# A change to a kernel

A Trainium2 kernel in raw Bass. Each change is traced through the code before it is run; then its result is given, and at the end why.

## The kernel

This version passes the check below. Parts that the changes do not touch are left out, as marked.

~~~python
from contextlib import ExitStack
import concourse.bass as bass
from concourse import mybir
F32 = mybir.dt.float32
F32R = mybir.dt.float32r
I32 = mybir.dt.int32
U32 = mybir.dt.uint32
ALU = mybir.AluOpType
ACT = mybir.ActivationFunctionType
P = 128
QUADS = 4
QS = P // QUADS
HALF = 2 * P
BANK = 512
BANKS = 5
SELECTED = 10
SPAN = 8
RING = 5
TILE_SLOTS = 2
ID_SLOTS = 10
STAGE_OF = [0, 1, 2, 1, 2, 0, 1, 0, 1, 0]
def table_chunks(rows):
    chunks = -(-rows // P)
    while rows % chunks:
        chunks += 1
    return rows // chunks, chunks
def dlrm_tower(nc, bottom, ids, sel_ids, gather_tables, select_tables, w_top1, b_top1, w_top2, b_top2, w_top3, out):
    B, D = bottom.shape
    NGA, NSEL = len(gather_tables), len(select_tables)
    NF = NGA + NSEL
    HALVES = B // HALF
    TILES = 2 * HALVES
    PAIRS = NF * (NF - 1) // 2
    H1, H2 = w_top1.shape[1], w_top2.shape[1]
    M1, M2 = H1 // P, H2 // P
    QN = HALF // QUADS
    assert D == P and w_top1.shape[0] == D + PAIRS + D and NF < QS and M1 == 4 and M2 == 2
    NG = NF - 1
    PAIR_ROWS = [min(P, PAIRS - a) for a in range(0, PAIRS, P)]
    CH = len(PAIR_ROWS)
    X_ORDER = [CH] + list(reversed(range(CH)))
    ONES = -(-PAIR_ROWS[-1] // QS) * QS
    X_ROWS = PAIR_ROWS[:-1] + [ONES + 1, D]
    PACKS = []
# ... lines 45 to 51 left out
    PACKS_OF = [len([pack for pack in PACKS if pack[3] == c]) for c in range(CH)]
    POOL_PACKS = PACKS[5::6]
    SP_PACKS, ACT_PACKS = [[pack for pack in PACKS if pack not in POOL_PACKS][n::2] for n in range(2)]
    POOL_PACKS_OF = [len([pack for pack in POOL_PACKS if pack[3] == c]) for c in range(CH)]
    assert CH == 3
    NGR = -(-NGA // 4)
    GROUPS = [list(range(g * NGA // NGR, (g + 1) * NGA // NGR)) for g in range(NGR)]
    shapes = sorted({t.shape[0] for t in select_tables})
    FOURS = []
    for rows in shapes:
        of_shape = [i for i in range(NSEL) if select_tables[i].shape[0] == rows]
        FOURS += [(of_shape[a:a + 4],) + table_chunks(rows) for a in range(0, len(of_shape), 4)]
    K = FOURS[0][1]
    assert all(k == K for _, k, _ in FOURS) and all(four[-1] - four[0] == len(four) - 1 for four, _, _ in FOURS)
    CHUNKS = [table_chunks(t.shape[0])[1] for t in select_tables]
    CHUNK_AT = [sum(CHUNKS[:i]) for i in range(NSEL)]
    TWOS = [(four[a:a + 2], k, chunks) for four, k, chunks in FOURS for a in range(0, len(four), 2)]
    TWOS = TWOS[:1] + TWOS[-1:] + TWOS[1:-2] + [([i], k, chunks) for four, k, chunks in TWOS[-2:-1] for i in four]
    TABLE_ORDER = [i for two, _, _ in TWOS for i in two]
    PIECES = [(n, a, min(BANK // D, CHUNKS[i] - a)) for n, i in enumerate(TABLE_ORDER) for a in range(0, CHUNKS[i], BANK // D)]
    SPLIT_BY = [len([1 for x, _, _ in PIECES if x <= n]) for n in range(NSEL)]
    PIECES_OF = [[p for p, (n, _, _) in enumerate(PIECES) if TABLE_ORDER[n] in two] for two, _, _ in TWOS]
    SETS = [TWOS] + [FOURS] * (HALVES - 1)
    ONEHOTS = [[(j, c) for j, (_, _, chunks) in enumerate(sets) for c in range(chunks)] for sets in SETS]
    OH_AT = [sum(len(one) for one in ONEHOTS[:h]) for h in range(HALVES + 1)]
    ROW_IDS = sorted({c for _, _, c in FOURS})
    ROW_AT = {c: sum(x for x in ROW_IDS if x < c) for c in ROW_IDS}
    GRAMS = P // QUADS // SPAN
    TWO = QUADS // 2
    SIDE = P // 2
    ROWS = SIDE + TWO * NF
    COLS = TWO * NG
    def rows_behind(h, j):
        if h:
            return range(NGR) if j == max(0, len(FOURS) - 2) else range(0)
        return range(j - 1, NGR if j == len(TWOS) - 1 else j) if 0 < j <= NGR else range(0)
    def bottom_behind(h):
        return max(0, len(FOURS) - 2) if h else len(TWOS) - 1
    assert len(TWOS) - 1 <= NGR
    SET_START = [four[0] for four, _, _ in TWOS]
    use, fill, used, upto = {}, {}, [0] * BANKS, {}
    def take(*key):
        n = use["next"] = use.get("next", -1) + 1
        use[key] = (n % BANKS, used[n % BANKS])
        used[n % BANKS] += 1
        if key[0] != "select":
            fill[key] = len(fill) + 1
    def take_mlp(h, *layers):
        for layer in layers:
            for m in range({"mlp1": 2, "mlp2": M2, "mlp3": 1}[layer]):
                take(layer, h, m)
# ... lines 103 to 128 left out
    grams = nc.dram_tensor("grams", [TILES, QUADS, NF, NG, QS], F32, kind="Internal").ap()
    with ExitStack() as ctx:
        def sb(name, shape, dt=F32):
            return ctx.enter_context(nc.sbuf_tensor(name, shape, dt))
        def sem(name):
            return ctx.enter_context(nc.semaphore(name))
        ident = sb("ident", [P, P])
# ... lines 136 to 139 left out
        tab_hi = sb("tab_hi", [P, sum(CHUNKS), D], F32R)
        tab_lo = sb("tab_lo", [P, sum(CHUNKS), D], F32R)
        emb = sb("emb", [P, TILE_SLOTS, NGA, D])
        embT = sb("embT", [P, 2, P, NF])
        inter = sb("inter", [P, COLS, QS])
        misc = sb("misc", [P, (CH + 1) * HALF])
        x_hi = sb("x_hi", [P, M1 + 2, HALF], F32R)
        x_lo = sb("x_lo", [P, M1 + 2, HALF], F32R)
        w1_hi = sb("w1_hi", [P, CH + 1, H1], F32R)
        w1_lo = sb("w1_lo", [P, CH + 1, H1], F32R)
        w2_hi = sb("w2_hi", [P, M1, H2], F32R)
        w2_lo = sb("w2_lo", [P, M1, H2], F32R)
        small = sb("small", [P, 2 * M2])
        w3, b2 = small[:, 0:M2], small[:, M2:2 * M2]
        h2 = sb("h2", [P, M2, HALF])
        y = row_id[:, 0:TILES].bitcast(F32)
        y_rows = misc[0:TILES, CH * HALF:CH * HALF + P]
        packed = misc[:, 0:CH * HALF].rearrange("p (c n) -> p c n", c=CH)
        bot = misc[:, CH * HALF:(CH + 1) * HALF].rearrange("p (b d) -> p b d", d=D)
        PAIRS_AT, ODD_AT, H1_AT = 2, M1 + 1, [3, 4, 1, 2]
        stage = [misc, inter[:, :, :].rearrange("p c n -> p (c n)"), emb[:, 1, :, :].rearrange("p f d -> p (f d)")]
        assert max(CHUNKS) * D <= min(COLS * QS, NGA * D) and D * (HALF // P) == HALF and CH == 3 and len(TABLE_ORDER) == len(STAGE_OF)
        assert all(CHUNKS[i] * D <= (CH + 1) * HALF for n, i in enumerate(TABLE_ORDER) if STAGE_OF[n] == 0)
        wide = [packed[:, 0:2, :].rearrange("p c n -> p (c n)"), h2[:, :, :].rearrange("p m n -> p (m n)")]
        W1_ORDER = [2, 0, 1]
        W1_WIDE = [0, 1, 1]
        w2_raw = [wide[1 - half].rearrange("p (c n) -> p c n", n=H2) for half in range(2)]
        ident_hi = tab_lo[0:K, CHUNK_AT[TABLE_ORDER[-1]] + CHUNKS[TABLE_ORDER[-1]] - 1, 0:K]
        assert K <= D
        work = ctx.enter_context(nc.psum_tensor("work", [P, BANKS, BANK], F32))
        row_idf = ctx.enter_context(nc.psum_tensor("row_idf", [P, sum(ROW_IDS)], F32))
        gram = ctx.enter_context(nc.psum_tensor("gram", [P, 2, SPAN, SIDE], F32))
        hi_banks = gram[:, :, :, :].rearrange("p n q c -> p n (q c)")
# ... lines 173 to 176 left out
        row_idf_ready = sem("row_idf_ready")
        ident_zeroed = sem("ident_zeroed")
        ident_ready = sem("ident_ready")
        gram_zeroed = sem("gram_zeroed")
        table_staged = [sem(f"table_staged_{i}") for i in range(1 + max(STAGE_OF))]
        table_hi = sem("table_hi")
        table_lo = sem("table_lo")
        ident_hi_ready = sem("ident_hi_ready")
        hi_copied = sem("hi_copied")
        w1_bot_loaded = sem("w1_bot_loaded")
        w1_loaded = [sem(f"w1_loaded_{c}") for c in range(CH)]
        w2_loaded = [sem(f"w2_loaded_{half}") for half in range(2)]
        w1_bot_summed = sem("w1_bot_summed")
        w1_hi_ready = sem("w1_hi_ready")
        w1_split = sem("w1_split")
        w1_padded = sem("w1_padded")
        ones_zeroed = sem("ones_zeroed")
        ones_ready = sem("ones_ready")
        w2_hi_ready = sem("w2_hi_ready")
        w2_split = sem("w2_split")
# ... lines 197 to 214 left out
        def bank(*key):
            return work[:, use[key][0], :]
        def is_filled(eng, *key):
            eng.wait_ge(filled, fill[key])
        def is_freed(eng, *key):
            eng.wait_ge(freed[use[key][0]], use[key][1] + 1)
        def freeing(*key):
            return freed[use[key][0]]
        def by_tile(*key):
            return bank(*key)[:, 0:HALF].rearrange("d (s t b) -> d t s b", s=QUADS, t=2)
        def load_packs(eng, t, packs, loaded):
            for f, g, n, c, k in packs:
                eng.dma_start(packed[k:k + n, c, t % 2 * P:(t % 2 + 1) * P].rearrange("k (s n) -> k s n", s=QUADS),
                              grams[t, :, f, g:g + n, :].rearrange("s k n -> k s n")).then_inc(loaded[c], 16)
        def load_packs_of_half(eng, h):
            both = grams[2 * h:2 * h + 2].rearrange("t s f g n -> (t s) f g n")
            for f, g, n, c, k in PACKS:
                eng.dma_start(packed[k:k + n, c, :].rearrange("k (s n) -> k s n", s=2 * QUADS),
                              both[:, f, g:g + n, :].rearrange("s k n -> k s n")).then_inc(packs_loaded[c], 16)
        @block.sync
        def _(sp):
            sp.dma_start(ids_all[:, 0:2, :], ids_v[:, 0:2, :]).then_inc(ids_loaded[0], 16)
            for n, i in enumerate(TABLE_ORDER):
                ahead = [x for x in range(n) if STAGE_OF[x] == STAGE_OF[n]]
                if ahead:
                    sp.wait_ge(table_lo, SPLIT_BY[ahead[-1]])
                k, chunks = table_chunks(select_tables[i].shape[0])
                for part in (slice(0, k // 16 * 16), slice(k // 16 * 16, k)):
                    sp.dma_start(stage[STAGE_OF[n]][part, 0:chunks * D],
                                 select_tables[i].rearrange("(p c) d -> p (c d)", c=chunks)[part, :]).then_inc(table_staged[STAGE_OF[n]], 16)
                if i in SET_START:
                    j = SET_START.index(i)
                    two = slice(i, i + len(TWOS[j][0]))
                    sp.dma_start(ids_bc[:, two, :], sel_ids[0][:, two, :].to_broadcast([P, len(TWOS[j][0]), HALF])).then_inc(ids_bc_first[j], 16)
                if n == 3:
                    sp.dma_start(ids_all[:, 2:, :], ids_v[:, 2:ID_SLOTS, :]).then_inc(ids_loaded[1], 16)
            sp.wait_ge(table_lo, len(PIECES))
            sp.dma_start(bot[:, :, :], bottom_v[0]).then_inc(bot_loaded, 16)
            sp.wait_ge(w1_padded, 1)
            sp.dma_start(wide[W1_WIDE[2]][ONES:ONES + 1, :], b_top1.rearrange("(o n) -> o n", o=1)).then_inc(w1_loaded[2], 16)
            for n, c in enumerate(W1_ORDER):
                if n:
                    sp.wait_ge(w1_split, n)
                sp.dma_start(wide[W1_WIDE[c]][0:PAIR_ROWS[c], :], w_top1[D + c * P:D + c * P + PAIR_ROWS[c], :]).then_inc(w1_loaded[c], 16)
            def load_w2(half):
                sp.wait_ge(w1_split, CH + 1 - half)
                sp.dma_start(w2_raw[half], w_top2.rearrange("(c p) n -> p c n", p=P)[:, half * 2:half * 2 + 2, :]).then_inc(w2_loaded[half], 16)
            load_w2(1)
            def store(t):
                sp.wait_ge(extracted, (t + 1) * GRAMS)
                for q in range(QUADS):
                    row, col = q // TWO * SIDE + q % TWO * NF, q % TWO * NG
                    sp.dma_start(grams[t, q, 1:NF, :, :], inter[row + 1:row + NF, col:col + NG, :]).then_inc(stored, 16)
                sp.wait_ge(stored, 16 * QUADS * (t + 1))
            for h in range(HALVES):
                if h + 1 < HALVES:
                    sp.wait_ge(onehot_ready, OH_AT[h + 1])
                    sp.dma_start(ids_bc[:, :, :], sel_ids[h + 1].to_broadcast([P, NSEL, HALF])).then_inc(ids_bc_loaded, 16)
                store(2 * h)
                if h == 0:
                    load_w2(0)
                if h + 1 == HALVES:
                    sp.wait_ge(packed_split, CH * h)
                    load_packs(sp, 2 * h, PACKS, packs_loaded)
# ... lines 279 to 287 left out
                else:
                    if h:
                        sp.wait_ge(packed_split, CH * h)
                    else:
                        sp.wait_ge(w2_split, 1)
                    load_packs_of_half(sp, h)
            is_freed(sp, "y", 0)
            sp.dma_start(out_v[0], y_rows[0:HALVES, :].rearrange("m (s b) -> m s b", s=QUADS)).then_inc(y_stored, 16)
            sp.wait_ge(y_stored, 32)
        @block.gpsimd
        def _(pool):
            for c in ROW_IDS:
                pool.iota(row_id[:, ROW_AT[c]:ROW_AT[c] + c], pattern=[[1, c]], base=0, channel_multiplier=c).then_inc(row_id_ready, 1)
            pool.wait_ge(ident_zeroed, 1)
            pool.affine_select(out=ident[:, :], in_=ident[:, :], compare_op=ALU.not_equal, fill=1.0,
                               base=0, pattern=[[-1, P]], channel_multiplier=1).then_inc(ident_ready, 1)
            pool.wait_ge(ids_loaded[0], 16)
            for t in range(TILES):
                if t == 1:
                    pool.wait_ge(table_lo, SPLIT_BY[max(n for n, to in enumerate(STAGE_OF) if to == 2)])
                if t == 2:
                    pool.wait_ge(ids_loaded[1], 16)
                if t == ID_SLOTS:
                    pool.wait_ge(ids_loaded[2], 16)
                for g, features in enumerate(GROUPS):
                    if t >= TILE_SLOTS:
                        is_filled(pool, "rows", t - TILE_SLOTS, g)
                    for f in features:
                        pool.indirect_dma_start(
                            out=emb[:, t % TILE_SLOTS, f, :], out_offset=None, in_=gather_tables[f],
                            in_offset=bass.IndirectOffsetOnAxis(ap=ids_all[:, t % ID_SLOTS, f:f + 1].bitcast(U32), axis=0),
                        ).then_inc(gathered[t % TILE_SLOTS][g], 16)
            pool.wait_ge(packed_split, CH * (HALVES - 1))
            pool.wait_ge(stored, 16 * QUADS * TILES)
            load_packs(pool, TILES - 1, POOL_PACKS, packs_pool)
        @block.tensor
        def _(pe):
            def take_bank(*key):
                b, n = use[key]
                if n:
                    pe.wait_ge(freed[b], n)
                return work[:, b, :]
            def copy_hi(pieces):
                for p in pieces:
                    n, a, count = PIECES[p]
                    at = CHUNK_AT[TABLE_ORDER[n]] + a
                    pe.wait_ge(table_hi, n + 1)
                    if p >= 2:
                        pe.wait_ge(table_lo, p - 1)
                    nc.tensor.matmul(hi_banks[0:K, p % 2, 0:count * D], ident_hi, tab_hi[0:K, at:at + count, :].rearrange("p c d -> p (c d)"),
                                     start=True, stop=True).then_inc(hi_copied, 1)
            def select(h, j):
                four, k, chunks = SETS[h][j]
                banks = [take_bank("select", h, j, b) for b in range(-(-len(four) // 2))]
                for c in range(chunks):
                    if h == 0 and c == chunks - 2 and j + 1 < len(TWOS):
                        copy_hi(PIECES_OF[j + 1][:2])
                    at = OH_AT[h] + ONEHOTS[h].index((j, c))
                    pe.wait_ge(onehot_ready, at + 1)
                    for i, f in enumerate(four):
                        if h == 0 and c == 0:
                            pe.wait_ge(table_lo, SPLIT_BY[TABLE_ORDER.index(f)])
                        out = banks[i // 2][:, i % 2 * HALF:(i % 2 + 1) * HALF]
                        for part in (tab_hi, tab_lo):
                            mm = nc.tensor.matmul(out, part[0:k, CHUNK_AT[f] + c, :], onehot[0:k, at % RING, i * HALF:(i + 1) * HALF],
                                                  start=(c == 0 and i % 2 == 0 and part is tab_hi),
                                                  stop=(c == chunks - 1 and part is tab_lo), skip_group_check=True)
                    mm.then_inc(onehot_used, 1)
            def rows(t, groups):
                for g in groups:
                    features = GROUPS[g]
                    pe.wait_ge(gathered[t % TILE_SLOTS][g], (t // TILE_SLOTS + 1) * 16 * len(features))
                    out = take_bank("rows", t, g)
                    for j, f in enumerate(features):
                        last = nc.tensor.transpose(out[:, j * P:(j + 1) * P], emb[:, t % TILE_SLOTS, f, :], ident[:, :])
                    last.then_inc(filled, 1)
            def products(t, us):
                for b, n in enumerate(upto["gram", t]):
                    pe.wait_ge(freed[b], n)
                for u in us:
                    n = t * GRAMS + u
                    if n == 0:
                        pe.wait_ge(gram_zeroed, 1)
                    if n >= 2:
                        pe.wait_ge(extracted, n - 1)
                    for q in range(SPAN):
                        a = (u * SPAN + q) * QUADS
# ... lines 375 to 379 left out
            def bottom_rows(h):
                pe.wait_ge(bot_loaded, (h + 1) * 16)
                out = take_bank("bottom", h)
                for b in range(HALF // P):
                    last = nc.tensor.transpose(out[:, b * P:(b + 1) * P], bot[:, b, :], ident[:, :])
                last.then_inc(filled, 1)
            def mlp1(h):
# ... lines 387 to 389 left out
                for n, c in enumerate(X_ORDER):
# ... lines 391 to 393 left out
                    else:
                        pe.wait_ge(packed_split, h * CH + n)
                    for m, out in enumerate(blocks):
                        cols = slice(m * P, (m + 1) * P)
# ... lines 398 to 402 left out
            def mlp2(h):
                if h == 0:
                    pe.wait_ge(weights_loaded, 16 * 2)
                    pe.wait_ge(w2_split, 2)
                for m in range(M2):
                    out = take_bank("mlp2", h, m)[:, 0:HALF]
                    for c in range(M1):
                        if m == 0:
                            is_freed(pe, "mlp1", h, c // 2)
                        cols, at = slice(m * P, (m + 1) * P), H1_AT[c]
                        nc.tensor.matmul(out, w2_hi[:, c, cols], x_hi[:, at, :], start=(c == 0), stop=False)
                        nc.tensor.matmul(out, w2_hi[:, c, cols], x_lo[:, at, :], start=False, stop=False)
                        last = nc.tensor.matmul(out, w2_lo[:, c, cols], x_hi[:, at, :], start=False, stop=(c == M1 - 1))
                    last.then_inc(filled, 1)
            def mlp3(h):
                out = take_bank("mlp3", h, 0)
                for c in range(M2):
                    is_freed(pe, "mlp2", h, c)
                    for t in range(HALF // P):
                        last = nc.tensor.matmul(out[:, t:t + 1], h2[:, c, t * P:(t + 1) * P], w3[:, c:c + 1],
                                                start=(c == 0 and t == 0), stop=(c == M2 - 1), skip_group_check=True)
                last.then_inc(filled, 1)
            pe.wait_ge(ident_ready, 1)
            pe.wait_ge(ident_hi_ready, 1)
            copy_hi(PIECES_OF[0])
            for h in range(HALVES):
                for j in range(len(SETS[h])):
                    select(h, j)
                    if h == 0 and j + 1 < len(TWOS):
                        copy_hi(PIECES_OF[j + 1][2:])
                    rows(2 * h, rows_behind(h, j))
                    if j == bottom_behind(h):
                        bottom_rows(h)
# ... lines 436 to 453 left out
            is_freed(pe, "mlp3", HALVES - 1, 0)
            nc.tensor.transpose(out[0:TILES, 0:P], y, ident[:, :]).then_inc(filled, 1)
        def rows_out(eng, copy, t, g):
            f, k = GROUPS[g][0], len(GROUPS[g])
            is_filled(eng, "rows", t, g)
            copy(embT[:, t % 2, :, f:f + k],
                 bank("rows", t, g)[:, 0:k * P].rearrange("d (f n) -> d n f", n=P)).then_inc(freeing("rows", t, g), 1)
        @block.vector
        def _(dve):
            dve.memset(ident[:, :], 0.0).then_inc(ident_zeroed, 1)
            dve.wait_ge(row_id_ready, len(ROW_IDS))
            nc.vector.tensor_copy(row_idf[:, :], row_id[:, :]).then_inc(row_idf_ready, 1)
            dve.wait_ge(row_idf_ready, 1)
            def split_piece(p):
                n, a, count = PIECES[p]
                i = TABLE_ORDER[n]
                rows = slice(CHUNK_AT[i] + a, CHUNK_AT[i] + a + count)
                dve.wait_ge(hi_copied, p + 1)
                nc.vector.tensor_tensor(tab_lo[0:K, rows, :].rearrange("p c d -> p (c d)"), stage[STAGE_OF[n]][0:K, a * D:(a + count) * D],
                                        hi_banks[0:K, p % 2, 0:count * D], ALU.subtract).then_inc(table_lo, 1)
            def one_hot(h, n):
                j, c = ONEHOTS[h][n]
                four, k, chunks = SETS[h][j]
                at = OH_AT[h] + n
                if h == 0 and c == 0:
                    dve.wait_ge(ids_bc_first[j], 16)
                elif n == 0:
                    dve.wait_ge(ids_bc_loaded, 16 * h)
                if at >= RING:
                    dve.wait_ge(onehot_used, at - RING + 1)
                width = len(four) * HALF
                nc.vector.tensor_tensor(onehot[0:k, at % RING, 0:width],
                                        ids_bc[0:k, four[0]:four[-1] + 1, :].rearrange("p i n -> p (i n)"),
                                        row_idf[0:k, ROW_AT[chunks] + c:ROW_AT[chunks] + c + 1].to_broadcast([k, width]), ALU.is_equal).then_inc(onehot_ready, 1)
            def split_w1_bottom():
                dve.wait_ge(w1_bot_loaded, 32)
                nc.vector.tensor_tensor(wide[0], wide[0], wide[1], ALU.add).then_inc(w1_bot_summed, 1)
                dve.wait_ge(w1_bot_summed, 1)
                dve.memset(packed[ONES - QS:ONES, CH - 1, :], 0.0).then_inc(ones_zeroed, 1)
                dve.memset(packed[ONES:ONES + 1, CH - 1, :], 1.0).then_inc(ones_ready, 1)
                dve.memset(wide[1][ONES - QS:ONES + 1, :], 0.0).then_inc(w1_padded, 1)
                nc.vector.tensor_copy(w1_hi[:, CH, :], wide[0]).then_inc(w1_hi_ready, 1)
                dve.wait_ge(w1_hi_ready, 1)
                nc.vector.tensor_tensor(w1_lo[:, CH, :], wide[0], w1_hi[:, CH, :].bitcast(F32), ALU.subtract).then_inc(w1_split, 1)
            def split_w1(c):
                k, raw = X_ROWS[c], wide[W1_WIDE[c]]
                dve.wait_ge(w1_loaded[c], 32 if c == 2 else 16)
                nc.vector.tensor_copy(w1_hi[0:k, c, :], raw[0:k, :]).then_inc(w1_hi_ready, 1)
                dve.wait_ge(w1_hi_ready, W1_ORDER.index(c) + 2)
                nc.vector.tensor_tensor(w1_lo[0:k, c, :], raw[0:k, :], w1_hi[0:k, c, :].bitcast(F32), ALU.subtract).then_inc(w1_split, 1)
            def split_w2(half):
                cs = slice(2 * half, 2 * half + 2)
                dve.wait_ge(w2_loaded[half], 16)
                nc.vector.tensor_copy(w2_hi[:, cs, :], w2_raw[half]).then_inc(w2_hi_ready, 1)
                dve.wait_ge(w2_hi_ready, 2 - half)
                nc.vector.tensor_tensor(w2_lo[:, cs, :], w2_raw[half], w2_hi[:, cs, :].bitcast(F32), ALU.subtract).then_inc(w2_split, 1)
            def split_h1(h):
                for b in range(M1 // 2):
                    at = H1_AT[2 * b]
                    dve.wait_ge(h1_hi_ready, h * (M1 // 2) + b + 1)
                    nc.vector.scalar_tensor_tensor(out=x_lo[:, at:at + 2, :].rearrange("p m n -> p (m n)"), in0=bank("mlp1", h, b), scalar=0.0,
                                                   in1=x_hi[:, at:at + 2, :].bitcast(F32).rearrange("p m n -> p (m n)"),
                                                   op0=ALU.max, op1=ALU.subtract).then_inc(freeing("mlp1", h, b), 1)
            def split_packed(h):
                for n, c in enumerate(X_ORDER[1:]):
                    k = X_ROWS[c]
                    dve.wait_ge(packed_hi_ready, h * CH + n + 1)
                    nc.vector.tensor_tensor(x_lo[0:k, PAIRS_AT + c, :], packed[0:k, c, :], x_hi[0:k, PAIRS_AT + c, :].bitcast(F32), ALU.subtract).then_inc(packed_split, 1)
            def split_bottom(h):
                at = h % 2 * ODD_AT
                dve.wait_ge(bottom_hi_ready, h + 1)
                nc.vector.tensor_tensor(x_lo[:, at, :].rearrange("d (t s b) -> d t s b", t=2, s=QUADS), by_tile("bottom", h),
                                        x_hi[:, at, :].bitcast(F32).rearrange("d (t s b) -> d t s b", t=2, s=QUADS), ALU.subtract).then_inc(freeing("bottom", h), 1)
            dve.wait_ge(ident_ready, 1)
            nc.vector.tensor_copy(ident_hi, ident[0:K, 0:K]).then_inc(ident_hi_ready, 1)
            for h in range(HALVES):
                for n, (j, c) in enumerate(ONEHOTS[h]):
                    if h == 0 and c == 0:
                        for p in PIECES_OF[j]:
                            split_piece(p)
                    if h == 1 and n == RING:
                        split_w2(0)
                    if h > 1 and n == RING:
                        split_h1(h - 2)
                    one_hot(h, n)
                if h == 0:
                    dve.memset(gram[P // QUADS:SIDE, :, :, :], 0.0).then_inc(gram_zeroed, 1)
                    split_w1_bottom()
                split_bottom(h)
                if h:
                    split_packed(h - 1)
                if h == 0:
                    for c in W1_ORDER[:2]:
                        split_w1(c)
                if h == HALVES - 1:
                    split_h1(h - 1)
                for g in range(1, NGR, 2):
                    rows_out(dve, nc.vector.tensor_copy, 2 * h + 1, g)
                if h == 0:
                    split_w1(W1_ORDER[2])
                    split_w2(1)
            split_packed(HALVES - 1)
            split_h1(HALVES - 1)
        @block.scalar
        def _(act):
            def round_tables(j):
                for i in TWOS[j][0]:
                    n, rows = TABLE_ORDER.index(i), slice(CHUNK_AT[i], CHUNK_AT[i] + CHUNKS[i])
                    act.wait_ge(table_staged[STAGE_OF[n]], 32 * STAGE_OF[:n + 1].count(STAGE_OF[n]))
                    nc.scalar.copy(tab_hi[0:K, rows, :].rearrange("p c d -> p (c d)"), stage[STAGE_OF[n]][0:K, 0:CHUNKS[i] * D]).then_inc(table_hi, 1)
            def load_weights():
                act.wait_ge(table_lo, len(PIECES))
                act.dma_start(wide[0], w_top1[0:D, :]).then_inc(w1_bot_loaded, 16)
                act.dma_start(wide[1], w_top1[D + PAIRS:, :]).then_inc(w1_bot_loaded, 16)
                with nc.allow_non_contiguous_dma(reason="a few hundred elements"):
                    act.dma_start(w3[:, :], w_top3.rearrange("(c p) one -> p (c one)", p=P)).then_inc(weights_loaded, 16)
                    act.dma_start(b2[:, :], b_top2.rearrange("(c p) -> p c", p=P)).then_inc(weights_loaded, 16)
            def select_out(h, j):
                four, k, chunks = SETS[h][j]
                act.wait_ge(onehot_used, OH_AT[h] + max(x for x, one in enumerate(ONEHOTS[h]) if one[0] == j) + 1)
                for b in range(-(-len(four) // 2)):
                    two = four[2 * b:2 * b + 2]
                    f, n = NGA + two[0], len(two)
                    nc.scalar.copy(embT[:, :, :, f:f + n], bank("select", h, j, b)[:, 0:n * HALF].rearrange("d (f i p) -> d i p f", f=n, p=P)
                                   ).then_inc(freeing("select", h, j, b), 1)
            def extract(t, u):
                n = t * GRAMS + u
                act.wait_ge(grammed, n + 1)
                if t:
                    act.wait_ge(stored, 16 * QUADS * t)
                nc.scalar.copy(inter[0:ROWS, :, u * SPAN:(u + 1) * SPAN],
                               gram[0:ROWS, n % 2, :, 0:COLS].rearrange("f q g -> f g q")).then_inc(extracted, 1)
            def round_packed(h):
                if h:
                    is_filled(act, "mlp2", h - 1, M2 - 1)
                else:
                    act.wait_ge(ones_zeroed, 1)
                    act.wait_ge(ones_ready, 1)
                for c in X_ORDER[1:]:
                    k = X_ROWS[c]
                    if h + 1 < HALVES:
                        act.wait_ge(packs_loaded[c], 16 * PACKS_OF[c] * (h + 1))
                    else:
                        act.wait_ge(packs_loaded[c], 16 * (PACKS_OF[c] * (h + 2) - POOL_PACKS_OF[c]))
                        act.wait_ge(packs_pool[c], 16 * POOL_PACKS_OF[c])
                    nc.scalar.copy(x_hi[0:k, PAIRS_AT + c, :], packed[0:k, c, :]).then_inc(packed_hi_ready, 1)
            def round_bottom(h):
                is_filled(act, "bottom", h)
                if h > 1:
                    is_filled(act, "mlp1", h - 2, 1)
                nc.scalar.copy(x_hi[:, h % 2 * ODD_AT, :].rearrange("d (t s b) -> d t s b", t=2, s=QUADS), by_tile("bottom", h)).then_inc(bottom_hi_ready, 1)
            def relu1(h):
                for b in range(M1 // 2):
                    at = H1_AT[2 * b]
                    is_filled(act, "mlp1", h, b)
                    nc.scalar.activation(x_hi[:, at:at + 2, :].rearrange("p m n -> p (m n)"), bank("mlp1", h, b), ACT.Relu).then_inc(h1_hi_ready, 1)
            def relu2(h):
                if h == 0:
                    act.wait_ge(weights_loaded, 16 * 2)
                for m in range(M2):
                    is_filled(act, "mlp2", h, m)
                    nc.scalar.activation(h2[:, m, :], bank("mlp2", h, m)[:, 0:HALF], ACT.Relu, bias=b2[:, m:m + 1]).then_inc(freeing("mlp2", h, m), 1)
            def result(h):
                is_filled(act, "mlp3", h, 0)
                nc.scalar.copy(y.rearrange("p (t m) -> p t m", t=2)[:, :, h], bank("mlp3", h, 0)[:, 0:HALF // P]).then_inc(freeing("mlp3", h, 0), 1)
            for h in range(HALVES):
                if h:
                    act.wait_ge(grammed, 2 * h * GRAMS)
                if h == 0:
                    round_tables(0)
                    round_tables(1)
                for j in range(len(SETS[h])):
                    select_out(h, j)
                    if h == 0:
                        if j + 2 < len(TWOS):
                            round_tables(j + 2)
                        elif j + 2 == len(TWOS):
                            load_weights()
                    for g in rows_behind(h, j):
# ... lines 633 to 666 left out
NF = 27
D = 128
def kernel(**inputs):
# ... lines 670 to 675 left out
    def take(name, a):
        a = _np.ascontiguousarray(a)
        arrays[f"in_{name}"] = a
        return nc.dram_tensor(f"in_{name}", a.shape, _mybir.dt.from_np(a.dtype), kind="ExternalInput").ap()
# ... lines 680 to 685 left out
    at = [D + a * (a - 1) // 2 + b for a, b in pairs]
# ... lines 687 to 695 left out
    out = nc.dram_tensor("out_0", (ids.shape[0], 1), F32, kind="ExternalOutput").ap()
# ... lines 697 to 700 left out
~~~

## The check

Each version is built for the chip and then run in the instruction-level simulator with its race detector on. The run must end, and the outputs must be finite and agree with the reference within bounds. A version can fail by a data race, a semaphore race, a deadlock, NaN or inf, wrong values, a read of memory that it has not written, or a refusal by the build. The simulator fills memory that was never written with NaN and refuses most reads of bytes that still belong to an earlier tile.

## Change 1, to the kernel above

~~~diff
--- before.py
+++ after.py
@@ -18,7 +18,7 @@
 RING = 5
 TILE_SLOTS = 2
 ID_SLOTS = 10
-STAGE_OF = [0, 1, 2, 1, 2, 0, 1, 0, 1, 0]
+STAGE_OF = [0, 1, 2, 3, 0, 1, 2, 3, 0, 1]
 def table_chunks(rows):
     chunks = -(-rows // P)
     while rows % chunks:
@@ -143,6 +143,8 @@
         embT = sb("embT", [P, 2, P, NF])
         inter = sb("inter", [P, COLS, QS])
         misc = sb("misc", [P, (CH + 1) * HALF])
+        with nc.sbuf_tensor("raw_hi", [P, M1 + 2, HALF], F32) as raw_hi, nc.sbuf_tensor("raw_lo", [P, M1 + 2, HALF], F32) as raw_lo:
+            pass
         x_hi = sb("x_hi", [P, M1 + 2, HALF], F32R)
         x_lo = sb("x_lo", [P, M1 + 2, HALF], F32R)
         w1_hi = sb("w1_hi", [P, CH + 1, H1], F32R)
@@ -157,15 +159,12 @@
         packed = misc[:, 0:CH * HALF].rearrange("p (c n) -> p c n", c=CH)
         bot = misc[:, CH * HALF:(CH + 1) * HALF].rearrange("p (b d) -> p b d", d=D)
         PAIRS_AT, ODD_AT, H1_AT = 2, M1 + 1, [3, 4, 1, 2]
-        stage = [misc, inter[:, :, :].rearrange("p c n -> p (c n)"), emb[:, 1, :, :].rearrange("p f d -> p (f d)")]
-        assert max(CHUNKS) * D <= min(COLS * QS, NGA * D) and D * (HALF // P) == HALF and CH == 3 and len(TABLE_ORDER) == len(STAGE_OF)
+        stage = [misc, inter[:, :, :].rearrange("p c n -> p (c n)")] + [raw[:, 1:, :].rearrange("p c n -> p (c n)") for raw in (raw_hi, raw_lo)]
+        assert max(CHUNKS) * D <= min(COLS * QS, (M1 + 1) * HALF) and D * (HALF // P) == HALF and CH == 3 and len(TABLE_ORDER) == len(STAGE_OF)
         assert all(CHUNKS[i] * D <= (CH + 1) * HALF for n, i in enumerate(TABLE_ORDER) if STAGE_OF[n] == 0)
-        wide = [packed[:, 0:2, :].rearrange("p c n -> p (c n)"), h2[:, :, :].rearrange("p m n -> p (m n)")]
-        W1_ORDER = [2, 0, 1]
-        W1_WIDE = [0, 1, 1]
-        w2_raw = [wide[1 - half].rearrange("p (c n) -> p c n", n=H2) for half in range(2)]
-        ident_hi = tab_lo[0:K, CHUNK_AT[TABLE_ORDER[-1]] + CHUNKS[TABLE_ORDER[-1]] - 1, 0:K]
-        assert K <= D
+        w1_bot = [packed[:, 0:2, :].rearrange("p c n -> p (c n)"), h2[:, :, :].rearrange("p m n -> p (m n)")]
+        w1_raw = [stage[3][:, c * H1:(c + 1) * H1] for c in range(2)] + [w1_bot[1]]
+        w2_raw = stage[2][:, 0:M1 * H2]
         work = ctx.enter_context(nc.psum_tensor("work", [P, BANKS, BANK], F32))
         row_idf = ctx.enter_context(nc.psum_tensor("row_idf", [P, sum(ROW_IDS)], F32))
         gram = ctx.enter_context(nc.psum_tensor("gram", [P, 2, SPAN, SIDE], F32))
@@ -177,15 +176,13 @@
         row_idf_ready = sem("row_idf_ready")
         ident_zeroed = sem("ident_zeroed")
         ident_ready = sem("ident_ready")
-        gram_zeroed = sem("gram_zeroed")
         table_staged = [sem(f"table_staged_{i}") for i in range(1 + max(STAGE_OF))]
         table_hi = sem("table_hi")
         table_lo = sem("table_lo")
-        ident_hi_ready = sem("ident_hi_ready")
-        hi_copied = sem("hi_copied")
+        piece_hi = sem("piece_hi")
         w1_bot_loaded = sem("w1_bot_loaded")
         w1_loaded = [sem(f"w1_loaded_{c}") for c in range(CH)]
-        w2_loaded = [sem(f"w2_loaded_{half}") for half in range(2)]
+        w2_loaded = sem("w2_loaded")
         w1_bot_summed = sem("w1_bot_summed")
         w1_hi_ready = sem("w1_hi_ready")
         w1_split = sem("w1_split")
@@ -248,18 +245,15 @@
                     sp.dma_start(ids_bc[:, two, :], sel_ids[0][:, two, :].to_broadcast([P, len(TWOS[j][0]), HALF])).then_inc(ids_bc_first[j], 16)
                 if n == 3:
                     sp.dma_start(ids_all[:, 2:, :], ids_v[:, 2:ID_SLOTS, :]).then_inc(ids_loaded[1], 16)
+            sp.wait_ge(table_lo, SPLIT_BY[max(n for n, to in enumerate(STAGE_OF) if to == 3)])
+            for c in range(2):
+                sp.dma_start(w1_raw[c], w_top1[D + c * P:D + (c + 1) * P, :]).then_inc(w1_loaded[c], 16)
+            sp.dma_start(w2_raw.rearrange("p (c n) -> p c n", n=H2), w_top2.rearrange("(c p) n -> p c n", p=P)).then_inc(w2_loaded, 16)
             sp.wait_ge(table_lo, len(PIECES))
             sp.dma_start(bot[:, :, :], bottom_v[0]).then_inc(bot_loaded, 16)
             sp.wait_ge(w1_padded, 1)
-            sp.dma_start(wide[W1_WIDE[2]][ONES:ONES + 1, :], b_top1.rearrange("(o n) -> o n", o=1)).then_inc(w1_loaded[2], 16)
-            for n, c in enumerate(W1_ORDER):
-                if n:
-                    sp.wait_ge(w1_split, n)
-                sp.dma_start(wide[W1_WIDE[c]][0:PAIR_ROWS[c], :], w_top1[D + c * P:D + c * P + PAIR_ROWS[c], :]).then_inc(w1_loaded[c], 16)
-            def load_w2(half):
-                sp.wait_ge(w1_split, CH + 1 - half)
-                sp.dma_start(w2_raw[half], w_top2.rearrange("(c p) n -> p c n", p=P)[:, half * 2:half * 2 + 2, :]).then_inc(w2_loaded[half], 16)
-            load_w2(1)
+            sp.dma_start(w1_raw[2][0:PAIR_ROWS[2], :], w_top1[D + 2 * P:D + PAIRS, :]).then_inc(w1_loaded[2], 16)
+            sp.dma_start(w1_raw[2][ONES:ONES + 1, :], b_top1.rearrange("(o n) -> o n", o=1)).then_inc(w1_loaded[2], 16)
             def store(t):
                 sp.wait_ge(extracted, (t + 1) * GRAMS)
                 for q in range(QUADS):
@@ -271,8 +265,6 @@
                     sp.wait_ge(onehot_ready, OH_AT[h + 1])
                     sp.dma_start(ids_bc[:, :, :], sel_ids[h + 1].to_broadcast([P, NSEL, HALF])).then_inc(ids_bc_loaded, 16)
                 store(2 * h)
-                if h == 0:
-                    load_w2(0)
                 if h + 1 == HALVES:
                     sp.wait_ge(packed_split, CH * h)
                     load_packs(sp, 2 * h, PACKS, packs_loaded)
@@ -288,8 +280,6 @@
                 else:
                     if h:
                         sp.wait_ge(packed_split, CH * h)
-                    else:
-                        sp.wait_ge(w2_split, 1)
                     load_packs_of_half(sp, h)
             is_freed(sp, "y", 0)
             sp.dma_start(out_v[0], y_rows[0:HALVES, :].rearrange("m (s b) -> m s b", s=QUADS)).then_inc(y_stored, 16)
@@ -303,8 +293,6 @@
                                base=0, pattern=[[-1, P]], channel_multiplier=1).then_inc(ident_ready, 1)
             pool.wait_ge(ids_loaded[0], 16)
             for t in range(TILES):
-                if t == 1:
-                    pool.wait_ge(table_lo, SPLIT_BY[max(n for n, to in enumerate(STAGE_OF) if to == 2)])
                 if t == 2:
                     pool.wait_ge(ids_loaded[1], 16)
                 if t == ID_SLOTS:
@@ -327,25 +315,15 @@
                 if n:
                     pe.wait_ge(freed[b], n)
                 return work[:, b, :]
-            def copy_hi(pieces):
-                for p in pieces:
-                    n, a, count = PIECES[p]
-                    at = CHUNK_AT[TABLE_ORDER[n]] + a
-                    pe.wait_ge(table_hi, n + 1)
-                    if p >= 2:
-                        pe.wait_ge(table_lo, p - 1)
-                    nc.tensor.matmul(hi_banks[0:K, p % 2, 0:count * D], ident_hi, tab_hi[0:K, at:at + count, :].rearrange("p c d -> p (c d)"),
-                                     start=True, stop=True).then_inc(hi_copied, 1)
             def select(h, j):
                 four, k, chunks = SETS[h][j]
                 banks = [take_bank("select", h, j, b) for b in range(-(-len(four) // 2))]
                 for c in range(chunks):
-                    if h == 0 and c == chunks - 2 and j + 1 < len(TWOS):
-                        copy_hi(PIECES_OF[j + 1][:2])
                     at = OH_AT[h] + ONEHOTS[h].index((j, c))
                     pe.wait_ge(onehot_ready, at + 1)
                     for i, f in enumerate(four):
                         if h == 0 and c == 0:
+                            pe.wait_ge(table_hi, TABLE_ORDER.index(f) + 1)
                             pe.wait_ge(table_lo, SPLIT_BY[TABLE_ORDER.index(f)])
                         out = banks[i // 2][:, i % 2 * HALF:(i % 2 + 1) * HALF]
                         for part in (tab_hi, tab_lo):
@@ -366,8 +344,6 @@
                     pe.wait_ge(freed[b], n)
                 for u in us:
                     n = t * GRAMS + u
-                    if n == 0:
-                        pe.wait_ge(gram_zeroed, 1)
                     if n >= 2:
                         pe.wait_ge(extracted, n - 1)
                     for q in range(SPAN):
@@ -403,7 +379,7 @@
             def mlp2(h):
                 if h == 0:
                     pe.wait_ge(weights_loaded, 16 * 2)
-                    pe.wait_ge(w2_split, 2)
+                    pe.wait_ge(w2_split, 1)
                 for m in range(M2):
                     out = take_bank("mlp2", h, m)[:, 0:HALF]
                     for c in range(M1):
@@ -423,13 +399,9 @@
                                                 start=(c == 0 and t == 0), stop=(c == M2 - 1), skip_group_check=True)
                 last.then_inc(filled, 1)
             pe.wait_ge(ident_ready, 1)
-            pe.wait_ge(ident_hi_ready, 1)
-            copy_hi(PIECES_OF[0])
             for h in range(HALVES):
                 for j in range(len(SETS[h])):
                     select(h, j)
-                    if h == 0 and j + 1 < len(TWOS):
-                        copy_hi(PIECES_OF[j + 1][2:])
                     rows(2 * h, rows_behind(h, j))
                     if j == bottom_behind(h):
                         bottom_rows(h)
@@ -468,7 +440,7 @@
                 n, a, count = PIECES[p]
                 i = TABLE_ORDER[n]
                 rows = slice(CHUNK_AT[i] + a, CHUNK_AT[i] + a + count)
-                dve.wait_ge(hi_copied, p + 1)
+                dve.wait_ge(piece_hi, p + 1)
                 nc.vector.tensor_tensor(tab_lo[0:K, rows, :].rearrange("p c d -> p (c d)"), stage[STAGE_OF[n]][0:K, a * D:(a + count) * D],
                                         hi_banks[0:K, p % 2, 0:count * D], ALU.subtract).then_inc(table_lo, 1)
             def one_hot(h, n):
@@ -487,26 +459,26 @@
                                         row_idf[0:k, ROW_AT[chunks] + c:ROW_AT[chunks] + c + 1].to_broadcast([k, width]), ALU.is_equal).then_inc(onehot_ready, 1)
             def split_w1_bottom():
                 dve.wait_ge(w1_bot_loaded, 32)
-                nc.vector.tensor_tensor(wide[0], wide[0], wide[1], ALU.add).then_inc(w1_bot_summed, 1)
+                nc.vector.tensor_tensor(w1_bot[0], w1_bot[0], w1_bot[1], ALU.add).then_inc(w1_bot_summed, 1)
                 dve.wait_ge(w1_bot_summed, 1)
+                dve.memset(w1_bot[1][ONES - QS:ONES + 1, :], 0.0).then_inc(w1_padded, 1)
                 dve.memset(packed[ONES - QS:ONES, CH - 1, :], 0.0).then_inc(ones_zeroed, 1)
                 dve.memset(packed[ONES:ONES + 1, CH - 1, :], 1.0).then_inc(ones_ready, 1)
-                dve.memset(wide[1][ONES - QS:ONES + 1, :], 0.0).then_inc(w1_padded, 1)
-                nc.vector.tensor_copy(w1_hi[:, CH, :], wide[0]).then_inc(w1_hi_ready, 1)
+                nc.vector.tensor_copy(w1_hi[:, CH, :], w1_bot[0]).then_inc(w1_hi_ready, 1)
                 dve.wait_ge(w1_hi_ready, 1)
-                nc.vector.tensor_tensor(w1_lo[:, CH, :], wide[0], w1_hi[:, CH, :].bitcast(F32), ALU.subtract).then_inc(w1_split, 1)
+                nc.vector.tensor_tensor(w1_lo[:, CH, :], w1_bot[0], w1_hi[:, CH, :].bitcast(F32), ALU.subtract).then_inc(w1_split, 1)
             def split_w1(c):
-                k, raw = X_ROWS[c], wide[W1_WIDE[c]]
+                k = X_ROWS[c]
                 dve.wait_ge(w1_loaded[c], 32 if c == 2 else 16)
-                nc.vector.tensor_copy(w1_hi[0:k, c, :], raw[0:k, :]).then_inc(w1_hi_ready, 1)
-                dve.wait_ge(w1_hi_ready, W1_ORDER.index(c) + 2)
-                nc.vector.tensor_tensor(w1_lo[0:k, c, :], raw[0:k, :], w1_hi[0:k, c, :].bitcast(F32), ALU.subtract).then_inc(w1_split, 1)
-            def split_w2(half):
-                cs = slice(2 * half, 2 * half + 2)
-                dve.wait_ge(w2_loaded[half], 16)
-                nc.vector.tensor_copy(w2_hi[:, cs, :], w2_raw[half]).then_inc(w2_hi_ready, 1)
-                dve.wait_ge(w2_hi_ready, 2 - half)
-                nc.vector.tensor_tensor(w2_lo[:, cs, :], w2_raw[half], w2_hi[:, cs, :].bitcast(F32), ALU.subtract).then_inc(w2_split, 1)
+                nc.vector.tensor_copy(w1_hi[0:k, c, :], w1_raw[c][0:k, :]).then_inc(w1_hi_ready, 1)
+                dve.wait_ge(w1_hi_ready, c + 2)
+                nc.vector.tensor_tensor(w1_lo[0:k, c, :], w1_raw[c][0:k, :], w1_hi[0:k, c, :].bitcast(F32), ALU.subtract).then_inc(w1_split, 1)
+            def split_w2():
+                dve.wait_ge(w2_loaded, 16)
+                nc.vector.tensor_copy(w2_hi[:, :, :].rearrange("p c n -> p (c n)"), w2_raw).then_inc(w2_hi_ready, 1)
+                dve.wait_ge(w2_hi_ready, 1)
+                nc.vector.tensor_tensor(w2_lo[:, :, :].rearrange("p c n -> p (c n)"), w2_raw,
+                                        w2_hi[:, :, :].bitcast(F32).rearrange("p c n -> p (c n)"), ALU.subtract).then_inc(w2_split, 1)
             def split_h1(h):
                 for b in range(M1 // 2):
                     at = H1_AT[2 * b]
@@ -524,47 +496,55 @@
                 dve.wait_ge(bottom_hi_ready, h + 1)
                 nc.vector.tensor_tensor(x_lo[:, at, :].rearrange("d (t s b) -> d t s b", t=2, s=QUADS), by_tile("bottom", h),
                                         x_hi[:, at, :].bitcast(F32).rearrange("d (t s b) -> d t s b", t=2, s=QUADS), ALU.subtract).then_inc(freeing("bottom", h), 1)
-            dve.wait_ge(ident_ready, 1)
-            nc.vector.tensor_copy(ident_hi, ident[0:K, 0:K]).then_inc(ident_hi_ready, 1)
             for h in range(HALVES):
                 for n, (j, c) in enumerate(ONEHOTS[h]):
                     if h == 0 and c == 0:
                         for p in PIECES_OF[j]:
                             split_piece(p)
-                    if h == 1 and n == RING:
-                        split_w2(0)
                     if h > 1 and n == RING:
                         split_h1(h - 2)
                     one_hot(h, n)
                 if h == 0:
-                    dve.memset(gram[P // QUADS:SIDE, :, :, :], 0.0).then_inc(gram_zeroed, 1)
                     split_w1_bottom()
                 split_bottom(h)
                 if h:
                     split_packed(h - 1)
                 if h == 0:
-                    for c in W1_ORDER[:2]:
+                    for c in range(CH):
                         split_w1(c)
                 if h == HALVES - 1:
                     split_h1(h - 1)
                 for g in range(1, NGR, 2):
                     rows_out(dve, nc.vector.tensor_copy, 2 * h + 1, g)
                 if h == 0:
-                    split_w1(W1_ORDER[2])
-                    split_w2(1)
+                    split_w2()
             split_packed(HALVES - 1)
             split_h1(HALVES - 1)
         @block.scalar
         def _(act):
-            def round_tables(j):
-                for i in TWOS[j][0]:
-                    n, rows = TABLE_ORDER.index(i), slice(CHUNK_AT[i], CHUNK_AT[i] + CHUNKS[i])
-                    act.wait_ge(table_staged[STAGE_OF[n]], 32 * STAGE_OF[:n + 1].count(STAGE_OF[n]))
-                    nc.scalar.copy(tab_hi[0:K, rows, :].rearrange("p c d -> p (c d)"), stage[STAGE_OF[n]][0:K, 0:CHUNKS[i] * D]).then_inc(table_hi, 1)
+            def round_piece(p):
+                n, a, count = PIECES[p]
+                act.wait_ge(table_staged[STAGE_OF[n]], 32 * STAGE_OF[:n + 1].count(STAGE_OF[n]))
+                if p >= 2:
+                    act.wait_ge(table_lo, p - 1)
+                nc.scalar.copy(hi_banks[0:K, p % 2, 0:count * D].bitcast(F32R), stage[STAGE_OF[n]][0:K, a * D:(a + count) * D]).then_inc(piece_hi, 1)
+            def round_table(n):
+                i = TABLE_ORDER[n]
+                rows = slice(CHUNK_AT[i], CHUNK_AT[i] + CHUNKS[i])
+                nc.scalar.copy(tab_hi[0:K, rows, :].rearrange("p c d -> p (c d)"), stage[STAGE_OF[n]][0:K, 0:CHUNKS[i] * D]).then_inc(table_hi, 1)
+            def round_first(j):
+                for p in PIECES_OF[j][:2]:
+                    round_piece(p)
+                round_table(PIECES[PIECES_OF[j][0]][0])
+            def round_others(j):
+                for p in PIECES_OF[j][2:]:
+                    round_piece(p)
+                if len(TWOS[j][0]) > 1:
+                    round_table(PIECES[PIECES_OF[j][-1]][0])
             def load_weights():
                 act.wait_ge(table_lo, len(PIECES))
-                act.dma_start(wide[0], w_top1[0:D, :]).then_inc(w1_bot_loaded, 16)
-                act.dma_start(wide[1], w_top1[D + PAIRS:, :]).then_inc(w1_bot_loaded, 16)
+                act.dma_start(w1_bot[0], w_top1[0:D, :]).then_inc(w1_bot_loaded, 16)
+                act.dma_start(w1_bot[1], w_top1[D + PAIRS:, :]).then_inc(w1_bot_loaded, 16)
                 with nc.allow_non_contiguous_dma(reason="a few hundred elements"):
                     act.dma_start(w3[:, :], w_top3.rearrange("(c p) one -> p (c one)", p=P)).then_inc(weights_loaded, 16)
                     act.dma_start(b2[:, :], b_top2.rearrange("(c p) -> p c", p=P)).then_inc(weights_loaded, 16)
@@ -589,6 +569,7 @@
                 else:
                     act.wait_ge(ones_zeroed, 1)
                     act.wait_ge(ones_ready, 1)
+                    act.wait_ge(w2_split, 1)
                 for c in X_ORDER[1:]:
                     k = X_ROWS[c]
                     if h + 1 < HALVES:
@@ -620,13 +601,16 @@
                 if h:
                     act.wait_ge(grammed, 2 * h * GRAMS)
                 if h == 0:
-                    round_tables(0)
-                    round_tables(1)
+                    round_first(0)
+                    round_others(0)
+                    round_first(1)
                 for j in range(len(SETS[h])):
+                    if h == 0 and j + 1 < len(TWOS):
+                        round_others(j + 1)
                     select_out(h, j)
                     if h == 0:
                         if j + 2 < len(TWOS):
-                            round_tables(j + 2)
+                            round_first(j + 2)
                         elif j + 2 == len(TWOS):
                             load_weights()
                     for g in rows_behind(h, j):
~~~

### Trace

1. The hunks in diff order.
 - `STAGE_OF` becomes 0,1,2,3,0,1,2,3,0,1: four staging buffers.
 - `raw_hi`/`raw_lo` are allocated and released just before `x_hi`/`x_lo`. Stages 2 and 3 become `raw[:, 1:, :]`. `wide` and `ident_hi` go; `w1_bot` and `w1_raw` come, and `w2_raw` becomes `stage[2][:, 0:M1 * H2]`.
 - Semaphores `gram_zeroed`, `ident_hi_ready` and `hi_copied` go. `piece_hi` comes, and `w2_loaded` becomes a single semaphore.
 - SP: the loads of `w1_raw[0]`, `w1_raw[1]` and `w2_raw` move to after a new `table_lo` wait, ahead of the one for `len(PIECES)`, and `load_w2` goes.
 - Pool: the wait before tile 1 goes.
 - PE: `copy_hi` goes, `select` gains a `table_hi` wait, and the `gram_zeroed` wait goes.
 - DVE: `split_piece` waits on `piece_hi`, the weight splits are reshaped, and the gram memset goes.
 - ACT: `round_piece` writes `hi_banks`, `round_table` writes `tab_hi`, and `round_packed(0)` waits on `w2_split`.

2. Shapes. `len(STAGE_OF)` is 10, so there are ten selected tables. With `NF=27` there are 17 gathered ones, so NGR=5 and PAIRS=351, giving pair rows 128, 128, 95 and ONES=96. In the full case of five pairs, the reordered `TWOS` has pairs at positions 0-1, 2-3, 4-5, 6-7, then singles 8 and 9, and `len(TWOS)-1 = 5` fits NGR. Table sizes are not printed. The old stage-0 assertion holds position 0 to 8 chunks, so that table has at most two pieces of four chunks. The new cap is 1280/128 = 10 chunks. An exact size for the largest table cannot be formed.

3. The new operand of `round_piece`: `nc.scalar.copy(hi_banks[...].bitcast(F32R), stage[...])`. The Trainium skill's PSUM page lets ScalarE write 4-byte dtypes to PSUM, and F32R has four bytes. DVE then takes one PSUM input and one SBUF input, within the limit of one PSUM tensor. Legal. For the bank, piece p uses p%2 and waits `table_lo >= p-1`, meaning piece p-2 has been read. ACT writing bank 0 for p=2 therefore follows the DVE read of p=0.

4. Does ACT or DVE stall for ever? ACT runs pieces 0-3, then 4 and 5, then `round_others(1)` before `select_out(0, 0)`. With two pieces per table, p=6 needs `table_lo >= 5`, so DVE must split piece 4, which follows the one-hots of set 0. Those need `onehot_used` from PE. PE's `select(0,0)` needs `table_hi` 1 and 2, both issued before `round_first(1)`, and takes a bank on its first use. It proceeds without `select_out`. In a middle trip, j=2, outstanding banks are a few selects and one rows group out of five. The last set has no `round_others`. No cycle appears.

5. Who holds the staging bytes until their last reader is done? For n=4, STAGE_OF is 0, so `ahead` is [0] and SP runs `sp.wait_ge(table_lo, SPLIT_BY[ahead[-1]])`, which is `table_lo >= SPLIT_BY[0]`: 2 with two pieces, 1 with one. It then issues `sp.dma_start(stage[0][part, ...], ...)`. Stage 0 has two readers in the new code: `split_piece` on DVE, and on ACT both `round_piece` and `round_table`.

6. Is the `round_table(0)` read ordered before that DMA? ACT's order is `round_piece(0)`, `round_piece(1)`, then `round_table(0)`, which copies `stage[0][0:K, 0:CHUNKS[i]*D]` into `tab_hi` and increments `table_hi`. DVE's `split_piece(1)` waits only `dve.wait_ge(piece_hi, p + 1)`, so `piece_hi >= 2`, and increments `table_lo` to 2. Both increments of `piece_hi` come from instructions ahead of `round_table(0)`. So `table_lo` can reach 2 while `round_table(0)` is queued or running, and SP then starts overwriting its source.

7. Could another wait supply the edge? SP's path up to n=4 waits on nothing but `table_lo`. DVE's path to the second increment has `piece_hi`, and at its start `ident_zeroed`'s own memset and `row_id_ready`/`row_idf_ready`. None follows `round_table`. PE's new `pe.wait_ge(table_hi, ...)` protects PE only, and PE gives SP nothing at this point. With one piece per table the threshold is 1, earlier still. A third piece would put a later ACT instruction into the count, but step 2 excludes that for position 0. In the old code `copy_hi` waited `table_hi >= n+1` and DVE waited `hi_copied`, so each `table_lo` covered the ACT read. The change removes that chain. The read and the write of stage 0 are unordered.

8. The same pattern elsewhere. At n=5, SP reuses stage 1 on `SPLIT_BY[1]`, while `round_table(1)` comes after the last piece of table 1: unordered again for one or two pieces. The `w1_raw` loads into stage 3 wait `SPLIT_BY[7]`, and `round_table(7)` follows its last piece: again unordered. `w2_raw` into stage 2 is covered when position 6 is the first of a pair, since its `round_table` precedes table 7's last piece on ACT's FIFO queue.

9. Aliasing of `raw_hi`/`raw_lo` with `x_hi`/`x_lo`. Stages 2 and 3 sit on slots 1-5, assuming the released space is taken again at once. `round_bottom(0)` writes slot 0, disjoint. `round_packed(0)` writes slots 2-4 of `x_hi`, where `w2_raw` sits in slots 1-4, and waits `w2_split >= 1`. `split_packed(0)` writes `x_lo` after `packed_hi_ready`, which follows `w2_split`, itself after the w1 splits on DVE. These close. How the builder treats a handle used after release is not shown.

10. The removed gram memset. `extract` reads `gram[0:118, ..., 0:52]`, and products presumably fill rows 0-53 and 64-117, though the deciding lines are left out. Rows 54-63 would keep whatever `round_piece` wrote, if K is at least 64 and four-chunk pieces reach both banks. K is not printed. Only rows 1 to 26 of each block go out through `store`, so the leftover would not reach an output.

11. Remaining waits. `w1_loaded[2]` receives two DMAs and is awaited at 32. `b_top1` lands on row 96 after `w1_padded`. `w2_loaded` receives one DMA and is awaited at 16. `emb` is no longer staging, so Pool's dropped wait guards nothing.

12. Forecast. The earliest fault is the stage 0 reload for table 4 against ACT's `round_table(0)`, with the stage 1 and `w1_raw` cases behind it. The missing edge exists on every schedule, even if the DMA's latency often lets the copy finish first. The expected failure is a data race. The remaining doubt is whether the detector judges by ordering or by actual overlap.

Verdict before the run: it fails with a data race (chance of passing: 17 in 100).

### Result

The version failed with a data race.

~~~text
RaceCondition: Single-core race (core 0)
WRITE(misc) without proper synchronization with prior op READ(misc) which is Activation instruction #3, but this WRITE is only synchronized with Activation instructions through #2. The current op is SDMA packets on HWDGE queue of SP (qSPDynamicHW) engines 0,1,2,3,4,5,6,7,8,9,10,11,12,13,14,15 (#12 on engine 0).
Prior Instruction I-6066 : ACT TensorCopy out=[dt.float32r@tab_hi_set+2560:[[10752, 125], [1, 1024]]] in=[dt.float32@misc_set:[[1024, 125], [1, 1024]]]  update:S[table_hi]++1
Current Instruction I-65 :  SP DMACopy wait:S[table_lo]>=2 out=[dt.float32@misc_set:[[1024, 112], [1, 1024]]] in=[dt.float32@in_tbl_9_set:[[1024, 112], [1, 1024]]] queue=qSPDynamicHW mode=Copy oob_is_err=True cce_op=AluOpType.bypass single_packet=False ant_dge_precooked=True  update:S[table_staged_0]+=16
~~~

## Trying a fix

Step 6 found it: I-6066 is `round_table(0)`, Activation #3, and I-65 is table 4's reload of `misc`, waiting only for `table_lo` 2, which reaches Activation #2. SP must also wait on `table_hi`, at every reload and, per step 8, before `w1_raw` and `w2_raw`.

~~~diff
--- before.py
+++ after.py
@@ -236,4 +236,5 @@
                 if ahead:
                     sp.wait_ge(table_lo, SPLIT_BY[ahead[-1]])
+                    sp.wait_ge(table_hi, ahead[-1] + 1)
                 k, chunks = table_chunks(select_tables[i].shape[0])
                 for part in (slice(0, k // 16 * 16), slice(k // 16 * 16, k)):
@@ -247,4 +248,5 @@
                     sp.dma_start(ids_all[:, 2:, :], ids_v[:, 2:ID_SLOTS, :]).then_inc(ids_loaded[1], 16)
             sp.wait_ge(table_lo, SPLIT_BY[max(n for n, to in enumerate(STAGE_OF) if to == 3)])
+            sp.wait_ge(table_hi, max(n for n, to in enumerate(STAGE_OF) if to == 3) + 1)
             for c in range(2):
                 sp.dma_start(w1_raw[c], w_top1[D + c * P:D + (c + 1) * P, :]).then_inc(w1_loaded[c], 16)
~~~

ACT raises `table_hi` once per table in table order, so the counts cover tables 0 to 5 before reuse and table 7 before the weight loads. Each awaited copy needs only tables already staged, so no cycle is expected. The released `raw_hi` and `raw_lo` space and the removed gram memset remain risks; K is 125 and the first table has two full pieces, which should leave finite gram rows. Left-out lines keep some doubt. Chance of passing: 83 in 100.

The patched version passed the check.

The run confirms that the reloads and weight loads now follow the ACT copies that read those bytes; the patched version was not run on a chip. The patch cures the fault and keeps the four stages. It gives up the overlap of a refill with the `round_table` that reads the same bytes. The try says that step 8 asks for a wait before `w2_raw`, but step 8 has that load covered when position 6 is the first of a pair: its wait on `table_lo` already includes table 7's last piece, which ACT issues after `round_table(6)`. The second hunk is needed for `w1_raw`, and `w2_raw` only stands behind it in SP's order. The second hunk was not tested alone, and no message named the weight loads. The `bot` load needs no new wait: `table_lo` at `len(PIECES)` follows the last table's pieces, which ACT issues after `round_table(8)`.

## Why change 1 failed

A wait covers only what precedes the counted increment. In the first kernel `copy_hi` waited `table_hi` at `n + 1` and DVE waited `hi_copied`, so `table_lo` implied that the whole-table copy was done.

The rule comes from the message and the code. The Trainium skill's architecture page says engines synchronise only through semaphores, so a chip could round overwritten rows too. Whether the overlap occurs in time there is not run.

The trace in hindsight. The trace's forecast was right, and steps 5 and 6 decided it.

Step 2 left sizes open. The message gives 125 partitions and 84 chunks in all (10752/128), so K is 125. Ten tables with 84 chunks also mean that at least one table has more than eight chunks, so three pieces. Step 4's walk with two pieces per table therefore does not cover every set.

Step 8's second places, the stage 1 reload and `w1_raw`, are real by the code. The patched version has `table_hi` waits there, though no run named them.

Steps 4, 9 and 10 rested partly on guesses: bank use, handles used after release, and the left-out `products`. The patched version keeps those parts and passes, which settles them for this simulator only.

To carry over. When a change adds or reorders a reader of a staging buffer, or removes a wait that ordered one, check that the waits in front of the buffer's refill, taken together, cover every reader, including one issued after the instruction whose result leads to the awaited count.
